# A change to a kernel

A Trainium2 kernel in raw Bass for eight cores. Each change is traced through the code before it is run; then its result is given, and at the end why.

## The inputs

From the reference program:

~~~python
kernel_name = 'mk_seq_preln_d1_jaxref_2048_0dc755'
~~~

The reference program's inputs, by name, type and shape, before any split over the cores:

~~~text
L0_attn_x: float32 [2, 4096, 2048]
L0_attn_wq: float32 [2048, 2048]
L0_attn_wk: float32 [2048, 512]
L0_attn_wv: float32 [2048, 512]
L0_attn_wo: float32 [2048, 2048]
L0_ffn_w_gate: float32 [8192, 2048]
L0_ffn_w_up: float32 [8192, 2048]
L0_ffn_w_down: float32 [2048, 8192]
~~~

## The kernel

This version passes the check below. Parts that the changes do not touch are left out, as marked.

~~~python
import numpy as np
from contextlib import ExitStack
import concourse.bass as bass
import concourse.mybir as mybir
from concourse.bass_utils import run_bass_kernel_spmd
from concourse.alu_op_type import AluOpType as OP
F32 = mybir.dt.float32
BF16 = mybir.dt.bfloat16
I32 = mybir.dt.int32
AF = mybir.ActivationFunctionType
AX = mybir.AxisListType.X
B, T, DM = 2, 4096, 2048
H, KVH, HD = 16, 4, 128
NREP = H // KVH
CH = 512
NCH = T // CH
KCH = DM // 128
SCALE = float(1.0 / np.sqrt(np.float32(HD)))
NEG = -1.0e30
EPS = 1e-5
FI = 8192
NTOK = 1024
NT = NTOK // 128
def build_nc():
    nc = bass.Bass("TRN2", target_bir_lowering=False)
    ctx = ExitStack()
    TE, VE, SE, SY, GP = nc.tensor, nc.vector, nc.scalar, nc.sync, nc.gpsimd
    def dram(name, shape, dt, kind):
        return nc.dram_tensor(name, shape, dt, kind=kind).ap()
    d_xq = dram("xq_rows", [NTOK, DM], F32, "ExternalInput")
    d_xkv = dram("x_kv", [T, DM], F32, "ExternalInput")
    d_xT = dram("x_cols", [40, 128, 2048], F32, "ExternalInput")
    d_wq = dram("wq", [16, 128, 2048], F32, "ExternalInput")
    d_wk = dram("wk", [4, 128, 2048], F32, "ExternalInput")
    d_wv = dram("wv", [4, 128, 2048], F32, "ExternalInput")
    d_wo = dram("wo", [16, 128, 2048], F32, "ExternalInput")
    d_wg = dram("wg", [64, 128, 2048], F32, "ExternalInput")
    d_wu = dram("wu", [64, 128, 2048], F32, "ExternalInput")
    d_wd = dram("wd_blocks", [64, 128, 2048], F32, "ExternalInput")
    d_mask = dram("mask", [128, CH], BF16, "ExternalInput")
    d_ident = dram("ident", [128, 128], BF16, "ExternalInput")
    d_identf = dram("identf", [128, 128], F32, "ExternalInput")
    d_out = dram("out", [NTOK, DM], F32, "ExternalOutput")
    d_h = dram("h_spill", [FI // 128, 128, NTOK], F32, "Internal")
    d_rsp = dram("res_spill", [NTOK, DM], F32, "Internal")
    d_q = [dram(f"q_spill{x}", [H, 128, NTOK], BF16, "Internal") for x in "hl"]
    d_k = [dram(f"k_spill{x}", [KVH, 128, T], BF16, "Internal") for x in "hl"]
    d_v = [dram(f"v_spill{x}", [KVH, 128, T // 128, HD], BF16, "Internal") for x in "hl"]
    d_o = [dram(f"o_spill{x}", [NT, KVH, 128, NREP * 128], BF16, "Internal") for x in "hl"]
    def sem(name):
        return ctx.enter_context(nc.semaphore(name))
    def sb(stack, name, shape, dt):
        return stack.enter_context(nc.sbuf_tensor(name, shape, dt))
    def ps(stack, name, shape, dt):
        return stack.enter_context(nc.psum_tensor(name, shape, dt))
    pbar = sem("pbar")
    bars = [0]
    def barrier():
        bars[0] += 5
        TE.drain().then_inc(pbar, 1)
        VE.drain().then_inc(pbar, 1)
        SE.drain().then_inc(pbar, 1)
        GP.drain().then_inc(pbar, 1)
        SY.drain().then_inc(pbar, 1)
        TE.wait_ge(pbar, bars[0])
        VE.wait_ge(pbar, bars[0])
        SE.wait_ge(pbar, bars[0])
        GP.wait_ge(pbar, bars[0])
        SY.wait_ge(pbar, bars[0])
    ident_s = sb(ctx, "ident_s", [128, 128], BF16)
    identf_s = sb(ctx, "identf_s", [128, 128], F32)
    eps_s = sb(ctx, "eps_s", [128, 1], F32)
    wacc = sb(ctx, "wacc", [128, 240], F32)
    wsml = sb(ctx, "wsml", [128, 16], F32)
    fin = sb(ctx, "fin", [128, 16], F32)
    s_cst, s_eps = sem("cst"), sem("eps")
    abs_src = [d[i] for d in (d_wg, d_wu, d_wd) for i in range(64)]
    ABS_N = 144
    ABS_V = 2 * (len(abs_src) - ABS_N)
    abs_in = [sem("abs_in0"), sem("abs_in1")]
    abs_done = sem("abs_done")
    def abs_load(a, buf):
        SE.dma_start(out=buf[:, (a % 2) * 2048:(a % 2 + 1) * 2048],
                     in_=abs_src[a]).then_inc(abs_in[a % 2], 16)
    def abs_sum(a, buf, end):
        sl = buf[:, (a % 2) * 2048:(a % 2 + 1) * 2048]
        SE.wait_ge(abs_in[a % 2], 16 * (a // 2 + 1))
        SE.activation(sl, sl, AF.Abs, accum_out=wacc[:, a:a + 1]).then_inc(abs_done, 1)
        if a + 2 < end:
            SE.wait_ge(abs_done, a + 1)
            abs_load(a + 2, buf)
    ABS_P = 80
    NCI = 10
    groups = [(ci, gi) for ci in range(NCI) for gi in range(16 if ci < 2 else 8)]
    NG = len(groups)
    first_group = [groups.index((ci, 0)) for ci in range(NCI)] + [NG]
    tiles_in = [[] for _ in range(NG)]
    loads_in = [[] for _ in range(NG)]
    blocks_in = [[] for _ in range(NG)]
    spread_after = {}
    for ci in range(1, NCI):
        f = first_group[ci - 1]
        at = 5 if ci == 1 else f
        spread_after[at] = ci
        for t in range(4):
            tiles_in[1 + t if ci == 1 else f - 4 + t].append(4 * ci + t)
            loads_in[at + (0, 0, 3, 4)[t]].append(4 * ci + t)
            blocks_in[at + (2, 3, 5, 6)[t]].append(4 * ci + t)
    def stage_p():
        st = ExitStack()
        x_sb = sb(st, "x_sb", [128, DM], F32)
        xt = sb(st, "xt", [128, 2 * 2048], F32)
        lnt = [[sb(st, f"lnt{x}0", [128, KCH * CH], BF16)] for x in "hl"]
        first_rows = ExitStack()
        x_first = sb(first_rows, "x_first", [128, 4 * DM], F32)
        first_rows.close()
        for x in range(2):
            lnt[x].append(sb(st, f"lnt{'hl'[x]}1", [128, KCH * CH], BF16))
        first_cols = ExitStack()
        xt_first = sb(first_cols, "xt_first", [128, 2 * 2048], F32)
        first_cols.close()
        wk = [sb(st, f"wk{x}", [128, KCH * 512], BF16) for x in "hl"]
        wv = [sb(st, f"wv{x}", [128, KCH * 512], BF16) for x in "hl"]
        wf = sb(st, "wf", [128, 3 * 2048], F32)
        wq = [sb(st, f"wq{x}", [128, 2 * 2048], BF16) for x in "hl"]
        og = [sb(st, f"og{x}", [128, 2 * 512], BF16) for x in "hl"]
        mean_b = sb(st, "mean_b", [128, 512], F32)
        bn6 = sb(st, "bn6", [128, 2 * 24], F32)
        bn2 = sb(st, "bn2", [128, 2 * 40], F32)
        std = sb(st, "std", [128, 40], F32)
        rst = sb(st, "rst", [128, 40], F32)
        pb = [ps(st, f"pb{i}", [128, 512], F32) for i in range(4)]
        mb = [ps(st, f"mb{i}", [128, 512], F32) for i in range(2)]
        rb = [ps(st, f"rb{i}", [128, 512], F32) for i in range(2)]
        x_in = [sem("x_in0"), sem("x_in1")]
        xf_in = [sem(f"xf_in{i}") for i in range(4)]
        x_free, ln_var, ln_std, ln_rst = sem("x_free"), sem("ln_var"), sem("ln_std"), sem("ln_rst")
        m_turned, m_copied = sem("m_turned"), sem("m_copied")
        t_in = [sem("t_in0"), sem("t_in1")]
        tf_in = [sem("tf_in0"), sem("tf_in1")]
        y_first = sem("y_first")
        y_sub, y_mul, y_hi, y_lo = sem("y_sub"), sem("y_mul"), sem("y_hi"), sem("y_lo")
        w_in = [sem(f"w_in{i}") for i in range(3)]
        w_hi, w_lo = sem("w_hi"), sem("w_lo")
        g_done, p_hi, p_lo = sem("g_done"), sem("p_hi"), sem("p_lo")
        o_st = [sem(f"o_st{i}") for i in range(2)]
        items = []
        item_of_q = {}
        for gq in range(32):
            item_of_q[gq] = len(items)
            items.append(("q", gq))
            if 13 <= gq < 21:
                items.append(("kv", gq - 13))
        kv_items_done = max(i for i, x in enumerate(items) if x[0] == "kv") + 1
        def items_for(gq):
            if gq >= 32:
                return []
            i = item_of_q[gq]
            return [i, i + 1] if 13 <= gq < 21 else [i]
        def item_dst(i, x):
            kind, n = items[i]
            if kind == "q":
                return wq[x][:, (n % 2) * 2048:(n % 2 + 1) * 2048]
            w = (wk, wv)[n // 4][x]
            return w[:, (n % 4) * 2048:(n % 4 + 1) * 2048]
        def item_src(i):
            return wf[:, (i % 3) * 2048:(i % 3 + 1) * 2048]
        def tile_rows(j):
            return d_xq[j * 128:(j + 1) * 128, :] if j < 8 else d_xkv[(j - 8) * 128:(j - 7) * 128, :]
        def sync():
            def load_x(j):
                if j < 4:
                    SY.dma_start(out=x_first[:, j * DM:(j + 1) * DM],
                                 in_=tile_rows(j)).then_inc(xf_in[j], 16)
                    return
                for e in (2 * j, 2 * j + 1):
                    if e >= 10:
                        SY.wait_ge(x_free, e - 9)
                    SY.dma_start(out=x_sb[:, (e % 2) * 1024:(e % 2 + 1) * 1024],
                                 in_=tile_rows(j)[:, (e % 2) * 1024:(e % 2 + 1) * 1024]
                                 ).then_inc(x_in[e % 2], 16)
            def load_t(n):
                if n in (2, 3):
                    SY.dma_start(out=block_src(n), in_=d_xT[n]).then_inc(tf_in[n - 2], 16)
                    return
                if n >= 4:
                    SY.wait_ge(y_lo, n - 1 if n >= 6 else n - 3)
                SY.dma_start(out=block_src(n), in_=d_xT[n]).then_inc(t_in[n % 2], 16)
            def load_w(i):
                kind, n = items[i]
                if i >= 3:
                    SY.wait_ge(w_lo, i - 2)
                src = d_wq[n % 16] if kind == "q" else (d_wk, d_wv)[n // 4][n % 4]
                SY.dma_start(out=item_src(i), in_=src).then_inc(w_in[i % 3], 16)
            def store(g):
                ci, gi = groups[g]
                SY.wait_ge(p_lo, g + 1)
                for x in range(2):
                    if ci < 2:
                        dst = d_q[x][gi, :, ci * 512:(ci + 1) * 512]
                    elif gi < 4:
                        dst = d_k[x][gi, :, (ci - 2) * 512:(ci - 1) * 512]
                    else:
                        dst = d_v[x][:, :, (ci - 2) * 4 + gi - 4, :].rearrange("g p c -> p g c")
                    src = og[x][:, (g % 2) * 512:(g % 2 + 1) * 512]
                    if ci >= 2 and gi >= 4:
                        src = src.rearrange("p (g c) -> p g c", g=KVH)
                    SY.dma_start(out=dst, in_=src).then_inc(o_st[g % 2], 16)
            load_x(0)
            load_x(1)
            SY.dma_start(out=identf_s[:, :], in_=d_identf).then_inc(s_cst, 16)
            SY.dma_start(out=ident_s[:, :], in_=d_ident).then_inc(s_cst, 16)
            load_x(2)
            load_x(3)
            load_t(0)
            load_w(0)
            for n in range(1, 4):
                load_t(n)
            load_w(1)
            load_w(2)
            load_x(4)
            for g in range(NG):
                if g >= 1:
                    store(g - 1)
                for i in items_for(g + 3):
                    load_w(i)
                for n in loads_in[g]:
                    load_t(n)
                if g + 1 < NG:
                    for j in tiles_in[g + 1]:
                        if j > 4:
                            load_x(j)
            store(NG - 1)
            for i in range(2):
                SY.wait_ge(o_st[i], 32 * (NG // 2))
        def tensor():
            def spread(j):
                ci, t = divmod(j, 4)
                TE.wait_ge(ln_rst, j + 1)
                if t == 0 and ci >= 2:
                    TE.wait_ge(m_copied, ci - 1)
                    TE.wait_ge(y_mul, 4 * (ci - 1))
                c = slice(t * 128, (t + 1) * 128)
                TE.transpose(mb[ci % 2][:, c], bn2[:, 2 * j:2 * j + 1].to_broadcast([128, 128]),
                             identf_s[:, :])
                TE.transpose(rb[ci % 2][:, c], rst[:, j:j + 1].to_broadcast([128, 128]),
                             identf_s[:, :]).then_inc(m_turned, 1)
            TE.wait_ge(s_cst, 32)
            for j in range(4):
                spread(j)
            for g, (ci, gi) in enumerate(groups):
                if ci < 2:
                    TE.wait_ge(w_lo, item_of_q[g] + 1)
                elif g == 32:
                    TE.wait_ge(w_lo, kv_items_done)
                if g >= 4:
                    TE.wait_ge(p_lo, g - 3)
                xh, xl = lnt[0][ci % 2], lnt[1][ci % 2]
                out = pb[g % 4][:, :]
                for k in range(KCH):
                    a, z = (k == 0), (k == KCH - 1)
                    ks = slice(k * 512, (k + 1) * 512)
                    if gi == 0 and k % 4 == 0:
                        TE.wait_ge(y_lo, 4 * ci + k // 4 + 1)
                    if gi < 4 or ci < 2:
                        if ci < 2:
                            c = (g % 2) * 2048 + k * 128
                            wh, wl = wq[0][:, c:c + 128], wq[1][:, c:c + 128]
                        else:
                            c = k * 512 + gi * 128
                            wh, wl = wk[0][:, c:c + 128], wk[1][:, c:c + 128]
                        TE.matmul(out, wh, xh[:, ks], start=a, stop=False)
                        TE.matmul(out, wh, xl[:, ks], start=False, stop=False)
                        t = TE.matmul(out, wl, xh[:, ks], start=False, stop=z)
                    else:
                        c = k * 512 + (gi - 4) * 128
                        TE.matmul(out, xh[:, c:c + 128], wv[0][:, ks], start=a, stop=False)
                        TE.matmul(out, xh[:, c:c + 128], wv[1][:, ks], start=False, stop=False)
                        t = TE.matmul(out, xl[:, c:c + 128], wv[0][:, ks], start=False, stop=z)
                t.then_inc(g_done, 1)
                if g in spread_after:
                    for t in range(4):
                        spread(4 * spread_after[g] + t)
        def block_dst(n, x):
            ci, q = divmod(n, 4)
            return lnt[x][ci % 2][:, q * 2048:(q + 1) * 2048]
        def block_src(n):
            if n in (2, 3):
                return xt_first[:, (n - 2) * 2048:(n - 1) * 2048]
            return xt[:, (n % 2) * 2048:(n % 2 + 1) * 2048]
        def by_token(ap):
            return ap.rearrange("p (k c) -> p k c", k=4)
        def scalar():
            def root(j):
                SE.wait_ge(ln_var, j + 1)
                SE.activation(std[:, j:j + 1], bn2[:, 2 * j + 1:2 * j + 2], AF.Sqrt,
                              bias=eps_s[:, 0:1], scale=1.0).then_inc(ln_std, 1)
            def mean_copy(ci):
                SE.wait_ge(m_turned, 4 * (ci + 1))
                if ci >= 1:
                    SE.wait_ge(y_sub, 4 * ci - 1)
                SE.copy(mean_b[:, :], mb[ci % 2][:, :]).then_inc(m_copied, 1)
            def block_hi(n):
                ci = n // 4
                SE.wait_ge(y_mul, n + 1)
                if n % 4 == 0 and ci >= 2:
                    SE.wait_ge(g_done, first_group[ci - 1])
                SE.copy(block_dst(n, 0), block_src(n)).then_inc(y_hi, 1)
            def weight_hi(i):
                kind, n = items[i]
                SE.wait_ge(w_in[i % 3], 16 * (i // 3 + 1))
                if kind == "q" and n >= 2:
                    SE.wait_ge(g_done, n - 1)
                SE.copy(item_dst(i, 0), item_src(i)).then_inc(w_hi, 1)
            SE.wait_ge(s_eps, 1)
            abs_first = first_group[2]
            abs_next = 0
            for j in range(4):
                root(j)
            mean_copy(0)
            weight_hi(0)
            block_hi(0)
            for n in range(1, 4):
                block_hi(n)
            for g in range(NG):
                for i in items_for(g + 1):
                    weight_hi(i)
                for j in tiles_in[g]:
                    root(j)
                if g >= 1 and g - 1 in spread_after:
                    mean_copy(spread_after[g - 1])
                if g == abs_first:
                    SE.wait_ge(w_lo, len(items))
                    abs_load(0, wf)
                    abs_load(1, wf)
                if g > abs_first and abs_next < ABS_P:
                    abs_sum(abs_next, wf, ABS_P)
                    abs_next += 1
                for n in blocks_in[g]:
                    block_hi(n)
                SE.wait_ge(g_done, g + 1)
                if g >= 2:
                    SE.wait_ge(o_st[g % 2], 32 * (g // 2))
                SE.copy(og[0][:, (g % 2) * 512:(g % 2 + 1) * 512],
                        pb[g % 4][:, :]).then_inc(p_hi, 1)
                if g > abs_first and (g % 4 == 0 or g >= NG - 4) and abs_next < ABS_P:
                    abs_sum(abs_next, wf, ABS_P)
                    abs_next += 1
            assert abs_next == ABS_P
        def vector():
            def stats(j):
                c = 24 * (j % 2)
                for e in (2 * j, 2 * j + 1):
                    if j < 4:
                        VE.wait_ge(xf_in[j], 16)
                        x = x_first[:, j * DM:(j + 1) * DM]
                    else:
                        VE.wait_ge(x_in[e % 2], 16 * (e // 2 - 3))
                        x = x_sb[:, :]
                    for k in (2 * (e % 2), 2 * (e % 2) + 1):
                        t = VE.bn_stats(bn6[:, c + 6 * k:c + 6 * (k + 1)],
                                        x[:, 512 * k:512 * (k + 1)])
                    if j >= 4:
                        t.then_inc(x_free, 1)
                VE.drain()
                VE.bn_aggr(bn2[:, 2 * j:2 * j + 2], bn6[:, c:c + 24]).then_inc(ln_var, 1)
                VE.wait_ge(ln_std, j + 1)
                VE.reciprocal(rst[:, j:j + 1], std[:, j:j + 1]).then_inc(ln_rst, 1)
            def first_sub():
                VE.wait_ge(t_in[0], 16)
                VE.wait_ge(m_copied, 1)
                x = by_token(block_src(0))
                VE.tensor_tensor(x, x, mean_b[:, :].unsqueeze(1).to_broadcast([128, 4, 512]),
                                 op=OP.subtract).then_inc(y_first, 1)
            def block_mul(n):
                ci = n // 4
                if n == 0:
                    VE.wait_ge(y_first, 1)
                else:
                    VE.wait_ge(y_sub, n)
                if n % 4 == 0:
                    VE.wait_ge(m_turned, 4 * (ci + 1))
                x = by_token(block_src(n))
                VE.tensor_tensor(x, x, rb[ci % 2][:, :].unsqueeze(1).to_broadcast([128, 4, 512]),
                                 op=OP.mult).then_inc(y_mul, 1)
            def block_lo(n):
                VE.wait_ge(y_hi, n + 1)
                VE.tensor_tensor(block_dst(n, 1), block_src(n), block_dst(n, 0),
                                 op=OP.subtract).then_inc(y_lo, 1)
            def weight_lo(i):
                VE.wait_ge(w_hi, i + 1)
                VE.tensor_tensor(item_dst(i, 1), item_src(i), item_dst(i, 0),
                                 op=OP.subtract).then_inc(w_lo, 1)
            VE.memset(eps_s[:, :], EPS).then_inc(s_eps, 1)
            for j in range(4):
                stats(j)
            first_sub()
            block_mul(0)
            weight_lo(0)
            block_lo(0)
            block_mul(1)
            block_mul(2)
            block_lo(1)
            block_mul(3)
            block_lo(2)
            block_lo(3)
            for g in range(NG):
                for i in items_for(g + 1):
                    weight_lo(i)
                for j in tiles_in[g]:
                    stats(j)
                for n in blocks_in[g]:
                    block_mul(n)
                    block_lo(n)
                VE.wait_ge(p_hi, g + 1)
                c = slice((g % 2) * 512, (g % 2 + 1) * 512)
                VE.tensor_tensor(og[1][:, c], pb[g % 4][:, :], og[0][:, c],
                                 op=OP.subtract).then_inc(p_lo, 1)
        def gpsimd():
            for n in range(1, 4 * NCI):
                ci = n // 4
                if n in (2, 3):
                    GP.wait_ge(tf_in[n - 2], 16)
                else:
                    GP.wait_ge(t_in[n % 2], 16 * (n // 2 if n >= 4 else 1))
                if n % 4 == 0 or n == 1:
                    GP.wait_ge(m_copied, ci + 1)
                x = by_token(block_src(n))
                GP.tensor_tensor(x, x, mean_b[:, :].unsqueeze(1).to_broadcast([128, 4, 512]),
                                 op=OP.subtract).then_inc(y_sub, 1)
        sync()
        tensor()
        vector()
        scalar()
        gpsimd()
        barrier()
        st.close()
    tile_order = (7, 0, 6, 1, 5, 2, 4, 3)
    units = [(g, i) for g in range(KVH) for i in tile_order]
    steps = [(u, g, i, c) for u, (g, i) in enumerate(units) for c in range(i + 1)]
    NS = len(steps)
    first_step, last_step = {}, {}
    for s, (u, g, i, c) in enumerate(steps):
        first_step.setdefault(u, s)
        last_step[u] = s
    GSTEPS = NS // KVH
    LE, LT = 8, 10
    RING = 11
    def stage_a():
        st = ExitStack()
        s_ring = sb(st, "s_ring", [128, RING * 2048], F32)
        kb = [[sb(st, f"kb{x}{i}", [128, T], BF16) for i in range(2)] for x in "hl"]
        vb = [[sb(st, f"vb{x}{i}", [128, T], BF16) for i in range(2)] for x in "hl"]
        mask_s = sb(st, "mask_s", [128, CH], BF16)
        qb = [sb(st, f"qb{x}", [128, 3 * 512], BF16) for x in "hl"]
        pt = [sb(st, f"pt{x}", [128, 4 * 512], BF16) for x in "hl"]
        of = sb(st, "of", [128, 512], F32)
        rb = sb(st, "rb", [128, 512], F32)
        ob = [sb(st, f"ob{x}", [128, 2 * 512], BF16) for x in "hl"]
        ab = sb(st, "ab2", [128, 2 * 2048], F32)
        av = sb(st, "av", [128, 3 * 1024], F32)
        cm = sb(st, "cm", [128, 16 * 4], F32)
        nb = sb(st, "nb", [128, 2 * 4], F32)
        dn = sb(st, "dn", [128, 2 * 32], F32)
        ds = sb(st, "ds", [128, 4], F32)
        rd = sb(st, "rd", [128, 2 * 4], F32)
        sp = [ps(st, f"sp{i}", [128, 512], F32) for i in range(3)]
        tp = [ps(st, f"tp{i}", [128, 512], F32) for i in range(2)]
        op = [ps(st, f"op{i}", [128, 512], F32) for i in range(2)]
        rp = ps(st, "rp", [128, 512], F32)
        av_in = [sem(f"av_in{i}") for i in range(3)]
        av_done = sem("av_done")
        kv_in = [sem("kv_in0"), sem("kv_in1")]
        q_in = [sem(f"q_in{i}") for i in range(3)]
        s_done, s_cp, s_nb, s_x = sem("s_done"), sem("s_cp"), sem("s_nb"), sem("s_x")
        a_t, a_hi, a_lo, a_v = sem("a_t"), sem("a_hi"), sem("a_lo"), sem("a_v")
        s_rd, s_r, s_rb, s_of = sem("s_rd"), sem("s_r"), sem("s_rb"), sem("s_of")
        s_oh, s_ol = sem("s_oh"), sem("s_ol")
        st_o = [sem("st_o0"), sem("st_o1")]
        END = NS + LT + 3
        def half_tile(h):
            return av[:, (h % 3) * 1024:(h % 3 + 1) * 1024]
        def ring(s, r):
            o = (s % RING) * 2048 + r * 512
            return s_ring[:, o:o + 512]
        def sync():
            def load_kv(g):
                if g >= 2:
                    SY.wait_ge(a_v, 4 * GSTEPS * (g - 1))
                for x in range(2):
                    SY.dma_start(out=kb[x][g % 2][:, :], in_=d_k[x][g]).then_inc(kv_in[g % 2], 16)
                for x in range(2):
                    SY.dma_start(out=vb[x][g % 2][:, :].rearrange("p (k c) -> p k c", c=128),
                                 in_=d_v[x][g]).then_inc(kv_in[g % 2], 16)
            def load_q(u):
                g, i = units[u]
                if u >= 3:
                    SY.wait_ge(s_done, 4 * (last_step[u - 3] + 1))
                for x in range(2):
                    SY.dma_start(out=qb[x][:, (u % 3) * 512:(u % 3 + 1) * 512].rearrange(
                                     "p (h c) -> p h c", h=4),
                                 in_=d_q[x][4 * g:4 * g + 4, :, i * 128:(i + 1) * 128].rearrange(
                                     "h p c -> p h c")).then_inc(q_in[u % 3], 16)
            def store_o(u):
                g, i = units[u]
                SY.wait_ge(s_ol, u + 1)
                for x in range(2):
                    SY.dma_start(out=d_o[x][i, g], in_=ob[x][:, (u % 2) * 512:(u % 2 + 1) * 512]
                                 ).then_inc(st_o[u % 2], 16)
            def load_half(h):
                if h >= 3:
                    SY.wait_ge(av_done, h - 2)
                SY.dma_start(out=half_tile(h),
                             in_=abs_src[ABS_N + h // 2][:, (h % 2) * 1024:(h % 2 + 1) * 1024]
                             ).then_inc(av_in[h % 3], 16)
            load_q(0)
            SY.dma_start(out=mask_s[:, :], in_=d_mask).then_inc(s_cst, 16)
            load_kv(0)
            load_q(1)
            load_kv(1)
            load_q(2)
            for h in range(3):
                load_half(h)
            next_half = 3
            for n in range(END + 1):
                if n >= 4 and n % 3 != 0 and next_half < ABS_V:
                    load_half(next_half)
                    next_half += 1
                for u in range(len(units)):
                    if u >= 3 and n == last_step[u - 3] + 1:
                        load_q(u)
                    if n == last_step[u] + LT + 3:
                        store_o(u)
                for g in range(2, KVH):
                    if n == GSTEPS * (g - 1) + LT + 2:
                        load_kv(g)
            assert next_half == ABS_V
            SY.wait_ge(st_o[0], 32 * 16)
            SY.wait_ge(st_o[1], 32 * 16)
        def tensor():
            def scores(s, r):
                u, g, i, c = steps[s]
                e = 4 * s + r
                if r == 0 and c == 0:
                    TE.wait_ge(q_in[u % 3], 32 * (u // 3 + 1))
                    if s % GSTEPS == 0:
                        TE.wait_ge(kv_in[g % 2], 64 * (g // 2 + 1))
                if e >= 3:
                    TE.wait_ge(s_cp, e - 2)
                qc = slice((u % 3) * 512 + r * 128, (u % 3) * 512 + (r + 1) * 128)
                kc = slice(c * 512, (c + 1) * 512)
                kh, kl = kb[0][g % 2][:, kc], kb[1][g % 2][:, kc]
                out = sp[e % 3][:, :]
                if c == i:
                    TE.matmul(out, ident_s[:, :], mask_s[:, :], start=True, stop=False)
                TE.matmul(out, qb[0][:, qc], kh, start=(c < i), stop=False)
                TE.matmul(out, qb[0][:, qc], kl, start=False, stop=False)
                TE.matmul(out, qb[1][:, qc], kh, start=False, stop=True).then_inc(s_done, 1)
            def turn(s, r):
                e = 4 * s + r
                if r == 0:
                    TE.wait_ge(s_x, 4 * (s + 1))
                if e >= 2:
                    TE.wait_ge(a_lo, e - 1)
                for h in range(4):
                    o = (s % RING) * 2048 + h * 512 + r * 128
                    t = TE.transpose(tp[e % 2][:, h * 128:(h + 1) * 128], s_ring[:, o:o + 128],
                                     identf_s[:, :])
                t.then_inc(a_t, 1)
            def values(e):
                s, r = divmod(e, 4)
                u, g, i, c = steps[s]
                TE.wait_ge(a_lo, e + 1)
                if c == 0 and r == 0 and u >= 2:
                    TE.wait_ge(s_of, u - 1)
                lo = 32 * r if c == i else 0
                vs = slice((c * 4 + r) * 128, (c * 4 + r + 1) * 128)
                vh, vl = vb[0][g % 2][:, vs], vb[1][g % 2][:, vs]
                pc = slice((e % 4) * 512, (e % 4 + 1) * 512)
                ph = pt[0][:, pc].rearrange("p (h c) -> p h c", h=4)[:, :, lo:]
                pl = pt[1][:, pc].rearrange("p (h c) -> p h c", h=4)[:, :, lo:]
                out = op[u % 2][:, :].rearrange("p (h c) -> p h c", h=4)[:, :, lo:]
                last = c == i and r == 3
                TE.matmul(out, vh, ph, start=(c == 0 and r == 0), stop=False)
                TE.matmul(out, vh, pl, start=False, stop=False)
                TE.matmul(out, vl, ph, start=False, stop=last).then_inc(a_v, 1)
                if last:
                    TE.wait_ge(s_rd, u + 1)
                    if u >= 1:
                        TE.wait_ge(s_rb, u)
                    for h in range(4):
                        k = (u % 2) * 4 + h
                        t = TE.transpose(rp[:, h * 128:(h + 1) * 128],
                                         rd[:, k:k + 1].to_broadcast([128, 128]), identf_s[:, :])
                    t.then_inc(s_r, 1)
            TE.wait_ge(s_cst, 48)
            for n in range(END):
                for r in range(4):
                    if n < NS:
                        scores(n, r)
                    if 0 <= n - LT < NS:
                        turn(n - LT, r)
                    e = 4 * (n - LT) + r - 2
                    if 0 <= e < 4 * NS:
                        values(e)
        def vector():
            def take(s, r):
                u, g, i, c = steps[s]
                e = 4 * s + r
                col = (s % 16) * 4 + r
                acc = cm[:, col:col + 1]
                VE.wait_ge(s_done, e + 1)
                if s >= RING and r == 0:
                    VE.wait_ge(a_t, 4 * (s - RING + 1))
                if c > 0:
                    VE.wait_ge(s_cp, e - 3)
                prev = (cm[:, ((s - 1) % 16) * 4 + r:((s - 1) % 16) * 4 + r + 1] if c > 0 else NEG)
                VE.tensor_scalar(ring(s, r), sp[e % 3][:, :], 1.0, prev, op0=OP.mult,
                                 op1=OP.max, accum_out=acc).then_inc(s_cp, 1)
            def p_low(e):
                c = slice((e % 4) * 512, (e % 4 + 1) * 512)
                VE.wait_ge(a_hi, e + 1)
                VE.tensor_tensor(pt[1][:, c], tp[e % 2][:, :], pt[0][:, c],
                                 op=OP.subtract).then_inc(a_lo, 1)
            def denom(u):
                n = units[u][1] + 1
                VE.wait_ge(s_x, 4 * (last_step[u] + 1))
                o = (u % 2) * 32
                VE.reduce_sum(ds[:, :], dn[:, o:o + 4 * n].rearrange("p (c h) -> p h c", h=4),
                              axis=AX)
                VE.drain()
                if u >= 2:
                    VE.wait_ge(s_r, u - 1)
                VE.reciprocal(rd[:, (u % 2) * 4:(u % 2 + 1) * 4], ds[:, :]).then_inc(s_rd, 1)
            def scale_o(u):
                VE.wait_ge(s_rb, u + 1)
                if u >= 1:
                    VE.wait_ge(s_ol, u)
                VE.tensor_tensor(of[:, :], op[u % 2][:, :], rb[:, :],
                                 op=OP.mult).then_inc(s_of, 1)
            def sum_half(h):
                VE.wait_ge(av_in[h % 3], 16 * (h // 3 + 1))
                VE.reduce_sum(wacc[:, ABS_N + h:ABS_N + h + 1], half_tile(h), axis=AX,
                              apply_absolute_value=True).then_inc(av_done, 1)
# ... lines 645 to 661 left out
            def expo(s, r):
                u, g, i, c = steps[s]
                SE.wait_ge(s_nb, u + 1)
                k = (u % 2) * 32 + c * 4 + r
                SE.activation(ring(s, r), ring(s, r), AF.Exp,
                              bias=nb[:, (u % 2) * 4 + r:(u % 2) * 4 + r + 1], scale=SCALE,
                              accum_out=dn[:, k:k + 1]).then_inc(s_x, 1)
            def p_high(e):
                SE.wait_ge(a_t, e + 1)
                if e >= 4:
                    SE.wait_ge(a_v, e - 3)
                SE.copy(pt[0][:, (e % 4) * 512:(e % 4 + 1) * 512],
                        tp[e % 2][:, :]).then_inc(a_hi, 1)
            def r_copy(u):
                SE.wait_ge(s_r, u + 1)
                if u >= 1:
                    SE.wait_ge(s_of, u)
                SE.copy(rb[:, :], rp[:, :]).then_inc(s_rb, 1)
            def o_high(u):
                SE.wait_ge(s_of, u + 1)
                if u >= 2:
                    SE.wait_ge(st_o[u % 2], 32 * (u // 2))
                SE.copy(ob[0][:, (u % 2) * 512:(u % 2 + 1) * 512], of[:, :]).then_inc(s_oh, 1)
# ... lines 685 to 704 left out
        def gpsimd():
            for n in range(END):
                for u in range(len(units)):
                    if n == last_step[u]:
                        s = last_step[u]
                        GP.wait_ge(s_cp, 4 * (s + 1))
                        if u >= 2:
                            GP.wait_ge(s_x, 4 * (last_step[u - 2] + 1))
                        GP.tensor_scalar(nb[:, (u % 2) * 4:(u % 2 + 1) * 4],
                                         cm[:, (s % 16) * 4:(s % 16 + 1) * 4], -SCALE, None,
                                         op0=OP.mult).then_inc(s_nb, 1)
                    if n == last_step[u] + LT + 2:
                        GP.wait_ge(s_oh, u + 1)
                        c = slice((u % 2) * 512, (u % 2 + 1) * 512)
                        GP.tensor_tensor(ob[1][:, c], of[:, :], ob[0][:, c],
                                         op=OP.subtract).then_inc(s_ol, 1)
# ... lines 721 to 750 left out
    NU = len(units_f)
    MAGIC = 12582912.0
    staged = []
    for n in range(32):
        staged.append(("o", n))
        if n >= 16:
            staged.append(("f", n - 16))
    staged += [("f", f) for f in range(16, 128)]
    staged += [("d", d) for d in range(64)]
    at_o = {n: m for m, (kind, n) in enumerate(staged) if kind == "o"}
    at_f = {n: m for m, (kind, n) in enumerate(staged) if kind == "f"}
    at_d = {n: m for m, (kind, n) in enumerate(staged) if kind == "d"}
    slot_of = [m % 3 if m < 48 else (3, 4, 0, 1, 2)[(m - 48) % 5] if m < 166 else (m - 165) % 3
               for m in range(len(staged))]
    fills, before_in_slot = [], []
    for m, s in enumerate(slot_of):
        fills.append(slot_of[:m + 1].count(s))
        before_in_slot.append(max([x for x in range(m) if slot_of[x] == s], default=None))
    def stage_f():
        st = ExitStack()
# ... lines 771 to 809 left out
        bank = [ps(st, f"fb{i}", [128, 512], F32) for i in range(6)]
# ... lines 811 to 830 left out
        ND = 64
# ... lines 832 to 836 left out
        def slot_ap(m):
            s = slot_of[m]
            t, c = (wf01, s) if s < 3 else (wf34, s - 3)
            return t[:, c * 2048:(c + 1) * 2048]
        def g_bank(u):
            return bank[(2, 4, 0)[u % 3]][:, :]
        def u_bank(u):
            return bank[(3, 5, 1)[u % 3]][:, :]
        def x1_block(i, ob):
            c = (i % 4) * DM + ob * 512
            return x1[i // 4][:, c:c + 512]
        def load(m):
            kind, n = staged[m]
# ... lines 850 to 855 left out
            elif kind == "d":
                src = d_wd[n]
            else:
                src = (d_wg, d_wu)[n // 4 % 2][n // 8 * 4 + n % 4]
            SY.dma_start(out=slot_ap(m), in_=src).then_inc(it_in[slot_of[m]], 16)
        def sync():
            def load_o(i):
                for x in range(2):
                    SY.dma_start(out=osb[i // 4][x][:, (i % 4) * 2048:(i % 4 + 1) * 2048].rearrange(
                                     "p (g c) -> p g c", g=KVH),
                                 in_=d_o[x][i].rearrange("g p c -> p g c")
                                 ).then_inc(ot_in[i // 4], 16)
            def load_x(i):
                SY.dma_start(out=x1[i // 4][:, (i % 4) * DM:(i % 4 + 1) * DM],
                             in_=d_xq[i * 128:(i + 1) * 128, :]).then_inc(r_in[i // 4], 16)
            def store_x1(p):
                half, ob = passes[p]
                for t in range(4):
                    i = half * 4 + t
                    SY.wait_ge(s_x1, 4 * p + t + 1)
                    SY.dma_start(out=d_rsp[i * 128:(i + 1) * 128, ob * 512:(ob + 1) * 512],
                                 in_=x1_block(i, ob)).then_inc(st_r[half], 16)
            def store_h(u):
                oc, half, it = units_f[u]
                SY.wait_ge(s_h, u + 1)
                SY.dma_start(out=d_h[oc * 4 + it, :, half * 512:(half + 1) * 512],
                             in_=hb[:, (u % 3) * 512:(u % 3 + 1) * 512]).then_inc(st_h[u % 3], 16)
# ... lines 883 to 907 left out
        def tensor():
# ... lines 909 to 929 left out
            def turn(i):
                TE.wait_ge(s_row, i + 1)
                for a in range(2):
                    if i >= 1:
                        TE.wait_ge(s_ev, 2 * (i - 1) + a + 1)
                    if i == 4:
                        TE.wait_ge(s_xb, 1)
                    for k in range(8):
                        c = (i % 2) * 2048 + (a * 8 + k) * 128
                        t = TE.transpose(tr[a][:, k * 128:(k + 1) * 128], xqr[:, c:c + 128],
                                         ident_s[:, :])
                    t.then_inc(s_t, 1)
            def spread(half):
                TE.wait_ge(s_xg, half + 1)
                TE.wait_ge(s_ev, 8 * half + 7)
                for t in range(4):
                    x = TE.transpose(trf[0][:, t * 128:(t + 1) * 128],
                                     s_gate[:, 4 * half + t:4 * half + t + 1].to_broadcast([128, 128]),
                                     identf_s[:, :])
                x.then_inc(s_xt, 1)
# ... lines 950 to 988 left out
        def first(m):
            kind, n = staged[m]
            SE.wait_ge(it_in[slot_of[m]], 16 * fills[m])
            if kind == "o":
                if n >= 2:
                    SE.wait_ge(o_mm, 4 * (n - 1))
                SE.copy(wo[0][:, (n % 2) * 2048:(n % 2 + 1) * 2048],
                        slot_ap(m)).then_inc(it_act, 1)
            else:
                e = n if kind == "f" else 128 + n
                if e >= 2:
                    SE.wait_ge(it_done, (at_f[e - 2] if e < 130 else at_d[e - 130]) + 1)
                half = wsml[:, 4 + n // 4 % 2:5 + n // 4 % 2] if kind == "f" else wsml[:, 6:7]
                SE.activation(sg3[:, (e % 2) * 2048:(e % 2 + 1) * 2048], slot_ap(m), AF.Sign,
                              bias=half, scale=1.0).then_inc(it_act, 1)
        def scalar():
            def root(half):
                SE.wait_ge(s_var, half + 1)
                SE.activation(s_std8[:, 4 * half:4 * half + 4], mean8[:, 4 * half:4 * half + 4, 1],
                              AF.Sqrt, bias=eps_s[:, 0:1], scale=1.0).then_inc(s_std, 1)
            def evict(i):
                if i == 4:
                    SE.wait_ge(o_mm, 128)
                for a in range(2):
                    SE.wait_ge(s_t, 2 * i + a + 1)
                    dst = xqt[i // 4][:, a * 4096:(a + 1) * 4096].rearrange("p (k c) -> p k c", k=8)
                    SE.copy(dst[:, :, (i % 4) * 128:(i % 4 + 1) * 128],
                            tr[a][:, :].rearrange("p (k c) -> p k c", k=8)).then_inc(s_ev, 1)
            def spread(half):
                SE.wait_ge(s_xt, half + 1)
                SE.copy(xsg[:, half * 512:(half + 1) * 512], trf[0][:, :]).then_inc(s_xb, 1)
            def silu(u):
                SE.wait_ge(s_tg, u + 1)
                c = slice((u % 3) * 512, (u % 3 + 1) * 512)
                SE.activation(tg[:, c], tg[:, c], AF.Silu).then_inc(s_sg, 1)
            def absolute(u):
                SE.wait_ge(s_h, u + 1)
                if u >= 2:
                    SE.wait_ge(s_hm, u - 1)
                SE.activation(h_abs[:, (u % 2) * 512:(u % 2 + 1) * 512],
                              hb[:, (u % 3) * 512:(u % 3 + 1) * 512], AF.Abs).then_inc(s_ab, 1)
# ... lines 1030 to 1055 left out
        def second(m):
# ... lines 1057 to 1062 left out
            elif kind == "d":
                if n >= 6:
                    VE.wait_ge(s_mm, 8 * (n - 5))
                VE.scalar_tensor_tensor(wd[:, (n % 6) * 2048:(n % 6 + 1) * 2048], slot_ap(m),
                                        wsml[:, 6:7], sg3[:, (n % 2) * 2048:(n % 2 + 1) * 2048],
                                        op0=OP.is_gt, op1=OP.min).then_inc(it_done, 1)
            else:
                oc, wi, kq = n // 8, n // 4 % 2, n % 4
                if n == 0:
# ... lines 1072 to 1080 left out
        def vector():
# ... lines 1082 to 1130 left out
            def quantise(i):
                x = x1[i // 4][:, (i % 4) * DM:(i % 4 + 1) * DM]
                if i % 4 == 0:
                    VE.wait_ge(st_r[i // 4], 256)
                VE.tensor_scalar(x, x, sm[:, 2 * i:2 * i + 1], s_quant[:, i:i + 1],
                                 op0=OP.subtract, op1=OP.mult)
                VE.drain()
                if i >= 2:
                    VE.wait_ge(s_t, 2 * (i - 1))
                VE.tensor_scalar(xqr[:, (i % 2) * 2048:(i % 2 + 1) * 2048], x, MAGIC, MAGIC,
                                 op0=OP.add, op1=OP.subtract).then_inc(s_row, 1)
            def gate(u):
                half = units_f[u][1]
                VE.wait_ge(s_g, u + 1)
                if u in (0, 4):
                    VE.wait_ge(s_xb, half + 1)
                VE.tensor_tensor(tg[:, (u % 3) * 512:(u % 3 + 1) * 512], g_bank(u),
                                 xsg[:, half * 512:(half + 1) * 512],
                                 op=OP.mult).then_inc(s_tg, 1)
            def hidden(u):
                c = slice((u % 3) * 512, (u % 3 + 1) * 512)
                VE.wait_ge(s_u, u + 1)
                VE.wait_ge(s_sg, u + 1)
                if u >= 3:
                    VE.wait_ge(st_h[u % 3], 16 * (u // 3))
                    VE.wait_ge(s_ab, u - 2)
                VE.tensor_tensor(hb[:, c], u_bank(u), tg[:, c], op=OP.mult).then_inc(s_h, 1)
            def largest(u):
                half = units_f[u][1]
                hm = hmx[:, half * 512:(half + 1) * 512]
                VE.wait_ge(s_ab, u + 1)
                if u == 0:
                    VE.wait_ge(s_z, 1)
                else:
                    VE.wait_ge(s_hm, u)
                VE.tensor_tensor(hm, hm, h_abs[:, (u % 2) * 512:(u % 2 + 1) * 512],
                                 op=OP.max).then_inc(s_hm, 1)
# ... lines 1168 to 1207 left out
        def gpsimd():
            GP.wait_ge(o_mm, 128)
            GP.memset(hmx[:, :], 0.0).then_inc(s_z, 1)
        dbank = bank + trf
        def hq_block(ic):
            t, c = hq_at[ic]
            return t[:, c:c + NTOK]
        def rows_cols(e):
            ob, t = divmod(e, 8)
            return slice(t * 128, (t + 1) * 128), slice(ob * 512, (ob + 1) * 512)
        def load_h(ic):
            if ic == 0:
                for i in range(3):
                    SE.wait_ge(st_h[i], 48)
            if ic == 4:
                for i in range(3):
                    SE.wait_ge(st_h[i], 16 * ((NU - i + 2) // 3))
            if ic >= 4:
                SE.wait_ge(s_hq, ic - 3)
            SE.dma_start(out=hf[:, (ic % 4) * NTOK:(ic % 4 + 1) * NTOK],
                         in_=d_h[ic]).then_inc(h_in[ic % 4], 16)
        def sync_down():
            def load_res(e):
                rows, cols = rows_cols(e)
                if e == 0:
                    SY.wait_ge(s_hq, 64)
                    SY.wait_ge(st_r[0], 256)
                    SY.wait_ge(st_r[1], 256)
                if e >= 8:
                    SY.wait_ge(st_o[e % 8], 16 * (e // 8))
                SY.dma_start(out=ro[:, (e % 8) * 512:(e % 8 + 1) * 512],
                             in_=d_rsp[rows, cols]).then_inc(ro_in[e % 8], 16)
            def store(e):
                rows, cols = rows_cols(e)
                SY.wait_ge(s_o, e + 1)
                SY.dma_start(out=d_out[rows, cols], in_=ro[:, (e % 8) * 512:(e % 8 + 1) * 512]
                             ).then_inc(st_o[e % 8], 16)
# ... lines 1245 to 1259 left out
        def tensor_down():
            TE.wait_ge(s_fin, 1)
            for t in range(8):
                x = TE.transpose(bank[t // 4][:, (t % 4) * 128:(t % 4 + 1) * 128],
                                 fin[:, 8 + t:9 + t].to_broadcast([128, 128]), identf_s[:, :])
            x.then_inc(s_rt, 1)
            for n in range(ND):
# ... lines 1267 to 1281 left out
        def scalar_down():
            SE.wait_ge(s_rt, 1)
            for a in range(2):
                SE.copy(rrb[:, a * 512:(a + 1) * 512], bank[a][:, :]).then_inc(s_rb, 1)
            for n in range(ND - 5):
                if n >= 1:
                    first(at_d[n + 5])
                if n < 15:
                    for ic in range(4 * n + 4, 4 * n + 8):
                        load_h(ic)
        def vector_down():
            def quantise(ic):
                h = hf[:, (ic % 4) * NTOK:(ic % 4 + 1) * NTOK]
                if ic % 2 == 1:
                    VE.wait_ge(s_pg, ic // 2 + 1)
                else:
                    VE.wait_ge(h_in[ic % 4], 16 * (ic // 4 + 1))
                    VE.tensor_tensor(h, h, rrb[:, :], op=OP.mult)
                    VE.drain()
                VE.tensor_scalar(hq_block(ic), h, MAGIC, MAGIC, op0=OP.add,
                                 op1=OP.subtract).then_inc(s_hq, 1)
            def finish(e):
                r = ro[:, (e % 8) * 512:(e % 8 + 1) * 512]
                VE.wait_ge(s_mm, 8 * 16 * (e // 8) + 120 + e % 8 + 1)
                VE.wait_ge(ro_in[e % 8], 16 * (e // 8 + 1))
                VE.scalar_tensor_tensor(r, dbank[e % 8][:, :], fin[:, e % 8:e % 8 + 1], r,
                                        op0=OP.mult, op1=OP.add).then_inc(s_o, 1)
# ... lines 1309 to 1322 left out
        def gpsimd_down():
            GP.wait_ge(s_rb, 2)
            for ic in range(1, 64, 2):
                h = hf[:, (ic % 4) * NTOK:(ic % 4 + 1) * NTOK]
                GP.wait_ge(h_in[ic % 4], 16 * (ic // 4 + 1))
                GP.tensor_tensor(h, h, rrb[:, :], op=OP.mult).then_inc(s_pg, 1)
# ... lines 1329 to 1345 left out
    ctx.close()
    return nc
def make_in_maps(L0_attn_x, L0_attn_wq, L0_attn_wk, L0_attn_wv, L0_attn_wo,
                 L0_ffn_w_gate, L0_ffn_w_up, L0_ffn_w_down):
    import ml_dtypes
    x = np.ascontiguousarray(np.asarray(L0_attn_x, dtype=np.float32))
    def blocks(w, rows, cols):
        w = np.asarray(w, dtype=np.float32)
        r, c = w.shape
        v = w.reshape(r // rows, rows // 128, 128, c // cols, cols)
        return np.ascontiguousarray(v.transpose(3, 0, 2, 1, 4)).reshape(-1, 128, rows // 128 * cols)
    wq = blocks(L0_attn_wq, DM, 128)
    wk = blocks(L0_attn_wk, 512, 512)
# ... lines 1359 to 1368 left out
    for c in range(8):
        b, j = c // 4, c % 4
        mask = np.where(kpos > qrow + j, np.float32(NEG), np.float32(0.0)).astype(ml_dtypes.bfloat16)
        in_maps.append({
            "xq_rows": np.ascontiguousarray(x[b, j::4]), "x_kv": x[b],
            "x_cols": np.concatenate([blocks(x[b, j::4].T, 512, 512), blocks(x[b].T, 512, 512)]),
# ... lines 1375 to 1377 left out
        })
    return in_maps
def assemble_out(results):
    out = np.empty((B, T, DM), dtype=np.float32)
    for c in range(8):
        b, j = c // 4, c % 4
        out[b, j::4] = results[c]["out"]
    return out
def kernel(**inputs):
    in_maps = make_in_maps(**inputs)
    nc = build_nc()
    res = run_bass_kernel_spmd(nc, in_maps, core_ids=list(range(8)))
    return assemble_out(res.results)
~~~

## The check

Each version is built for the chip and then run in the instruction-level simulator with its race detector on. The run must end, and the outputs must be finite and agree with the reference within bounds. A version can fail by a data race, a semaphore race, a deadlock, NaN or inf, wrong values, a read of memory that it has not written, or a refusal by the build. The simulator fills memory that was never written with NaN and refuses most reads of bytes that still belong to an earlier tile. The race detector takes semaphore waits and drains, with what follows from them, as order. Queue order serves between TensorE's matmuls and transposes, except in the row-tile case below; on another engine it does not order a compute instruction's write after an earlier compute instruction's read, whatever the distance. It also counts as data races, when nothing orders them, two engines on one PSUM bank and 32-partition quadrant, reads included; two matmuls from different row tiles of one tiling mode into one bank and quadrant; and two Pool instructions in which different Q7 cores both read or both write the same 16 partitions, the cores being counted from each operand's start partition. A wait on an engine's compute instruction covers its earlier compute instructions. Most reads of SBUF or PSUM bytes last written under another tensor's name are refused, padding included.

## Change 1, to the kernel above

~~~diff
--- before.py
+++ after.py
@@ -144,19 +144,20 @@
         w_hi, w_lo = sem("w_hi"), sem("w_lo")
         g_done, p_hi, p_lo = sem("g_done"), sem("p_hi"), sem("p_lo")
         o_st = [sem(f"o_st{i}") for i in range(2)]
+        kv_with = (6, 10, 14, 17, 21, 24, 26, 28)
         items = []
         item_of_q = {}
         for gq in range(32):
             item_of_q[gq] = len(items)
             items.append(("q", gq))
-            if 13 <= gq < 21:
-                items.append(("kv", gq - 13))
+            if gq in kv_with:
+                items.append(("kv", kv_with.index(gq)))
         kv_items_done = max(i for i, x in enumerate(items) if x[0] == "kv") + 1
         def items_for(gq):
             if gq >= 32:
                 return []
             i = item_of_q[gq]
-            return [i, i + 1] if 13 <= gq < 21 else [i]
+            return [i, i + 1] if gq in kv_with else [i]
         def item_dst(i, x):
             kind, n = items[i]
             if kind == "q":
@@ -298,7 +299,7 @@
             def mean_copy(ci):
                 SE.wait_ge(m_turned, 4 * (ci + 1))
                 if ci >= 1:
-                    SE.wait_ge(y_sub, 4 * ci - 1)
+                    SE.wait_ge(y_sub, 4 * ci - 2)
                 SE.copy(mean_b[:, :], mb[ci % 2][:, :]).then_inc(m_copied, 1)
             def block_hi(n):
                 ci = n // 4
@@ -366,18 +367,19 @@
                 VE.bn_aggr(bn2[:, 2 * j:2 * j + 2], bn6[:, c:c + 24]).then_inc(ln_var, 1)
                 VE.wait_ge(ln_std, j + 1)
                 VE.reciprocal(rst[:, j:j + 1], std[:, j:j + 1]).then_inc(ln_rst, 1)
-            def first_sub():
-                VE.wait_ge(t_in[0], 16)
-                VE.wait_ge(m_copied, 1)
-                x = by_token(block_src(0))
-                VE.tensor_tensor(x, x, mean_b[:, :].unsqueeze(1).to_broadcast([128, 4, 512]),
+            def first_sub(n):
+                VE.wait_ge(t_in[n], 16)
+                if n == 0:
+                    VE.wait_ge(m_turned, 4)
+                x = by_token(block_src(n))
+                VE.tensor_tensor(x, x, mb[0][:, :].unsqueeze(1).to_broadcast([128, 4, 512]),
                                  op=OP.subtract).then_inc(y_first, 1)
             def block_mul(n):
                 ci = n // 4
-                if n == 0:
-                    VE.wait_ge(y_first, 1)
+                if n < 2:
+                    VE.wait_ge(y_first, n + 1)
                 else:
-                    VE.wait_ge(y_sub, n)
+                    VE.wait_ge(y_sub, n - 1)
                 if n % 4 == 0:
                     VE.wait_ge(m_turned, 4 * (ci + 1))
                 x = by_token(block_src(n))
@@ -394,9 +396,10 @@
             VE.memset(eps_s[:, :], EPS).then_inc(s_eps, 1)
             for j in range(4):
                 stats(j)
-            first_sub()
+            first_sub(0)
             block_mul(0)
             weight_lo(0)
+            first_sub(1)
             block_lo(0)
             block_mul(1)
             block_mul(2)
@@ -417,13 +420,13 @@
                 VE.tensor_tensor(og[1][:, c], pb[g % 4][:, :], og[0][:, c],
                                  op=OP.subtract).then_inc(p_lo, 1)
         def gpsimd():
-            for n in range(1, 4 * NCI):
+            for n in range(2, 4 * NCI):
                 ci = n // 4
                 if n in (2, 3):
                     GP.wait_ge(tf_in[n - 2], 16)
                 else:
                     GP.wait_ge(t_in[n % 2], 16 * (n // 2 if n >= 4 else 1))
-                if n % 4 == 0 or n == 1:
+                if n % 4 == 0 or n == 2:
                     GP.wait_ge(m_copied, ci + 1)
                 x = by_token(block_src(n))
                 GP.tensor_tensor(x, x, mean_b[:, :].unsqueeze(1).to_broadcast([128, 4, 512]),
~~~

### Trace

1. The hunks, in order.
- Hunk 1: `kv_with = (6, 10, 14, 17, 21, 24, 26, 28)` moves the eight "kv" items; touches `items`, `item_of_q`, `kv_items_done`, `items_for`, hence `wf` slots, `w_in`, `w_hi`, `w_lo`, `wk`, `wv`.
- Hunk 2: the `y_sub` wait in `mean_copy` becomes `4 * ci - 2`; guards `mean_b`.
- Hunk 3: `first_sub(n)` waits `t_in[n]`, waits `m_turned >= 4` for n = 0, drops `m_copied`, and reads PSUM `mb[0]` in place of `mean_b`; `block_mul` waits `y_first >= n + 1` for n < 2, else `y_sub >= n - 1`.
- Hunk 4: VectorE calls `first_sub(0)`, and `first_sub(1)` after `weight_lo(0)`.
- Hunk 5: GpSimd starts at n = 2 and waits `m_copied` at n = 2.

2. Semaphore counts. GpSimd block n now brings `y_sub` to n − 1: n = 2 gives 1, n = 3 gives 2, n = 39 gives 38. `block_mul(2)` waits 1, `block_mul(21)` waits 20, `block_mul(39)` waits 38: each its own block. `mean_copy(ci)` must follow block 4ci − 1, whose count is 4ci − 2: ci = 1 waits 2 (block 3), ci = 9 waits 34 (block 35). `y_first` gets two increments, waited at 1 and 2 on VectorE. `t_in[1]` gets 16 from `load_t(1)`; its next load, n = 5, sits behind `SY.wait_ge(y_lo, n - 3)` = 2, which follows `block_lo(1)` and so `first_sub(1)`. GpSimd waits `16 * (5 // 2)` = 32 for n = 5, the second fill. All counts agree.

3. Item order, and who writes `wk` and `wv`. Are these bytes free when the earlier kv items land? `xt_first` is closed just before `wk` is allocated, so `wk[0]` (16 × 512 × 2 = 16384 bytes) may lie over `xt_first` (2 × 2048 × 4 = 16384 bytes). The first kv item follows q6: `item_of_q[6]` = 6, kv0 is item 7, written by `weight_hi(7)` at g = 5. On ScalarE this is behind `SE.wait_ge(g_done, g + 1)` for g = 0; group 0 waits `y_lo >= 4 * 0 + 12 // 4 + 1` = 4, so `block_lo(3)`, the last reader of `xt_first`, is complete. That wait closes it. The last kv item: q28 has seven kv items before it, index 35, kv7 is 36, `kv_items_done` = 37. `TE.wait_ge(w_lo, kv_items_done)` at g = 32 covers all eight, and 37 is reached at g = 27 on VectorE.

4. The `wf` ring with the new spacing. `load_w(i)` waits `w_lo >= i - 2`, the reader of slot i % 3 from item i − 3. At g = 3 SyncE loads items 6 and 7; item 7 waits `w_lo >= 5`, `weight_lo(4)`, issued at the start of VectorE's g = 3. At g = 4, item 8 (q7) waits item 5, issued at g = 4. At g = 5, item 9 waits item 6, at g = 5. At g = 6, item 10 waits item 7, at g = 5. Each waited item is consumed at a trip no later than g, and its load was issued at an earlier trip, so no cycle forms through these. For the closer pair 26, 28: q26 = 32, kv = 33, q27 = 34, q28 = 35, kv = 36; at g = 25 item 36 waits item 33, consumed at g = 25 and loaded at g = 23. `w_in` counts are `16 * (i // 3 + 1)` by item index, and `len(items)` stays 40. At g = 5, `load_t(4)` waits `y_lo >= 1`, long met. The ring holds.

5. Legality and value of the new operand. `VE.tensor_tensor(x, x, mb[0][:, :].unsqueeze(1).to_broadcast([128, 4, 512]), op=OP.subtract)` has one PSUM tensor input and an SBUF output. The Trainium skill, "PSUM — Partial Sum Buffer", allows VectorE at most one PSUM tensor input, so one is legal. `mb[0]` is written under that name by `spread(0..3)`; `m_turned` is incremented on the `rb` transpose after each `mb` transpose, and the check takes queue order between TensorE instructions, so `VE.wait_ge(m_turned, 4)` covers all 512 columns. `first_sub(1)` comes later on the same queue than that wait. The values equal what `mean_b` would hold.

6. The later overwrite of `mb[0]`. `spread(8)` (ci = 2) writes `mb[0]` after `TE.wait_ge(y_mul, 4 * (ci - 1))` = 4. `block_mul(3)` is later on VectorE than both `first_sub` calls, and a wait on an engine's compute instruction covers its earlier compute instructions. That write is ordered after the new reads.

7. Who else touches `mb[0]` at the start? ScalarE runs `mean_copy(0)`: `SE.wait_ge(m_turned, 4 * (ci + 1))` = 4, no `y_sub` wait since ci = 0, then `SE.copy(mean_b[:, :], mb[ci % 2][:, :]).then_inc(m_copied, 1)`. This reads the whole bank, [128, 512] fp32, all four quadrants. VectorE's `first_sub(0)` waits `t_in[0] >= 16` and `m_turned >= 4`, then reads the same bank on the same quadrants. Is either read ordered after the other? The removed line `VE.wait_ge(m_copied, 1)` was the only VectorE wait on that copy. The last VectorE wait on ScalarE before it is `VE.wait_ge(ln_std, j + 1)` = 4 in `stats(3)`, which covers `root(3)`, an instruction earlier than the copy. In the other direction, ScalarE's waits before the copy are `s_eps`, `ln_var` = 4 and `m_turned` = 4, the last reaching back through `ln_rst` = 4 to the reciprocal of `stats(3)`, which precedes `first_sub(0)`. `t_in[0]` comes from a DMA that waited on nothing. Both engines are released by the same `m_turned` = 4. The Trainium skill, "PSUM — Partial Sum Buffer", states that two engines on one bank and quadrant collide even when both only read, ScalarE with VectorE included, and the check counts that as a data race. The pair is unordered.

8. `first_sub(1)`. It follows `weight_lo(0)`, whose `VE.wait_ge(w_hi, i + 1)` = 1 waits for `weight_hi(0)`, issued on ScalarE after `mean_copy(0)`. That wait covers the copy, so the second read is ordered. GpSimd's first read of `mean_b`, n = 2, waits `m_copied >= 1`, and VectorE no longer reads `mean_b` at all.

9. Weighing. Counts, item order, ring and later overwrites close on printed lines. One fault remains: `first_sub(0)` on VectorE and `mean_copy(0)` on ScalarE read bank `mb[0]` with no wait or drain between them. The lack of order is in the program, so it holds on every schedule, and it is met at the start of `stage_p`, before any projection matmul. The run is expected to fail there as a data race of the PSUM bank kind.

Verdict before the run: it fails with a data race (chance of passing: 4 in 100).

### Result

The version failed with a data race.

~~~text
PsumBankConflict: PSUM bank conflict (core 0): DVE READ(mb0) and the earlier Activation READ(mb0) both use PSUM bank 4, partitions 0-31, and nothing orders them: the earlier instruction is Activation instruction #5 and engine DVE is only synchronized with Activation instructions through #4.
Prior Instruction I-6402 : ACT TensorCopy out=[dt.float32@mean_b_set:[[512, 128], [1, 512]]] in=[dt.float32@mb0_set:[[512, 128], [1, 512]]]  update:S[m_copied]++1
Current Instruction I-5587 : DVE TensorTensor out=[dt.float32@xt_set:[[4096, 128], [1, 2048]]] in=[dt.float32@xt_set:[[4096, 128], [1, 2048]], dt.float32@mb0_set:[[512, 128], [0, 4], [1, 512]]] op=AluOpType.subtract  update:S[y_first]++1
~~~

## Trying a fix

Step 7 found this fault. DVE READ(mb0) is `first_sub(0)`; Activation #5 is `mean_copy(0)`, after the four roots that VectorE's last wait covers (#4). A repair that keeps both reads on `mb[0]` must order them; holding the copy on `y_first` keeps VectorE free of `m_copied`, as the change intends.

~~~diff
--- before.py
+++ after.py
@@ -301,4 +301,6 @@
                 if ci >= 1:
                     SE.wait_ge(y_sub, 4 * ci - 2)
+                else:
+                    SE.wait_ge(y_first, 1)
                 SE.copy(mean_b[:, :], mb[ci % 2][:, :]).then_inc(m_copied, 1)
             def block_hi(n):
~~~

The copy now follows `first_sub(0)`, which needs only `t_in[0]` and `m_turned`, so no cycle forms. The copy precedes `weight_hi(0)`, `weight_lo(0)` and `first_sub(1)`, so the second read of `mb[0]` and the second `y_first` increment are both ordered after the new wait. The moved kv items and the `y_sub` counts recount cleanly; a fault hidden behind this early one is the remaining risk. Chance of passing: 93 in 100.

The patched version passed the check.

The pass confirms that the `y_first` wait orders the bank's two readers; the patched version was not run on a chip. It cures the fault and keeps both subtracts on VectorE reading `mb[0]`. It adds order elsewhere: `mean_copy(0)`, and `weight_hi(0)` and GpSimd's first subtract behind it, now also wait for block 0's load and subtract. A `VE.wait_ge(m_copied, 1)` before `first_sub(0)` reads would be another place.

## Why change 1 failed

The rule comes from the Trainium skill, "PSUM — Partial Sum Buffer": two engines may not access one bank and quadrant at once, reads included. Before the change, `first_sub` read the SBUF copy `mean_b` after `VE.wait_ge(m_copied, 1)`, so only ScalarE read the bank there. On a chip, the same page states that overlapping reads raise `PSUM_COLLISION` and mostly return wrong data; whether the two reads overlap in a given execution is not run.

The trace in hindsight. Step 7 decided it, and the first run bore it out. Step 3 left it open whether `wk[0]` lies over `xt_first`, and the result does not show the placement; the order that the step found holds either way. The patched version keeps the `kv_with` order and the changed `y_sub` and `y_first` waits of the change, so the check raised nothing against steps 2 to 4 and 6. There VectorE still has no wait on `m_copied`, and `first_sub(1)` stands behind the copy through the `w_hi` wait of `weight_lo(0)`, so the pass also supports step 8.

To carry over. When a read moves from an SBUF copy to the PSUM bank it was copied from, list every other engine that touches that bank on the same 32-partition quadrants, readers included, and find the wait or drain that orders each pair. A wait on the writer alone leaves two readers unordered.
